# A change to a kernel

A Trainium2 kernel in raw Bass. Each change is traced through the code before it is run; then its result is given, and at the end why.

## The inputs

The reference program's inputs, by name, type and shape:

~~~text
x: float32 [4, 512, 128]
ctx_1024: float32 [4, 77, 128]
L0_attn_Wq: float32 [128, 128]
L0_attn_Wk: float32 [128, 128]
L0_attn_Wv: float32 [128, 128]
L0_attn_Wo: float32 [128, 128]
L0_xattn_Wq: float32 [128, 128]
L0_xattn_bq: float32 [128]
L0_xattn_Wk: float32 [128, 128]
L0_xattn_bk: float32 [128]
L0_xattn_Wv: float32 [128, 128]
L0_xattn_bv: float32 [128]
L0_xattn_Wo: float32 [128, 128]
L0_xattn_bo: float32 [128]
L0_ffn_gate_w: float32 [8, 128]
L0_ffn_w1: float32 [8, 128, 256]
L0_ffn_w2: float32 [8, 256, 128]
L0_ffn_w3: float32 [8, 128, 256]
L1_attn_Wq: float32 [128, 128]
L1_attn_Wk: float32 [128, 128]
L1_attn_Wv: float32 [128, 128]
L1_attn_Wo: float32 [128, 128]
L1_attn_bo: float32 [128]
L1_attn_proj: float32 [16, 32, 8]
L1_xattn_ln_gamma: float32 [128]
L1_xattn_ln_beta: float32 [128]
L1_xattn_w_q: float32 [128, 1024]
L1_xattn_w_kv: float32 [128, 2048]
L1_xattn_w_out: float32 [1024, 128]
L1_xattn_b_out: float32 [128]
L1_xattn_gate: float32 [1]
L1_ffn_scores: float32 [512, 8]
L1_ffn_expert_weights: float32 [512, 2]
L1_ffn_expert_indices: int32 [512, 2]
L1_ffn_w1: float32 [8, 128, 512]
L1_ffn_w2: float32 [8, 512, 128]
L1_ffn_bias: float32 [128]
L2_attn_Wq: float32 [1024, 128]
L2_attn_Wk: float32 [1024, 128]
L2_attn_Wv: float32 [1024, 128]
L2_attn_pre_proj: float32 [16, 16]
L2_attn_post_proj: float32 [16, 16]
L2_attn_mem_k: float32 [16, 64, 64]
L2_attn_mem_v: float32 [16, 64, 64]
L2_attn_Wout: float32 [128, 1024]
L2_attn_bout: float32 [128]
L2_xattn_w_q: float32 [128, 128]
L2_xattn_b_q: float32 [128]
L2_xattn_w_k: float32 [128, 128]
L2_xattn_b_k: float32 [128]
L2_xattn_w_v: float32 [128, 128]
L2_xattn_b_v: float32 [128]
L2_xattn_w_o: float32 [128, 128]
L2_xattn_b_o: float32 [128]
L2_ffn_wr: float32 [128, 8]
L2_ffn_br: float32 [8]
L2_ffn_w1: float32 [8, 128, 512]
L2_ffn_b1: float32 [8, 512]
L2_ffn_w2: float32 [8, 512, 128]
L2_ffn_b2: float32 [8, 128]
L3_attn_Wq: float32 [128, 128]
L3_attn_bq: float32 [128]
L3_attn_Wk: float32 [128, 128]
L3_attn_bk: float32 [128]
L3_attn_Wv: float32 [128, 128]
L3_attn_bv: float32 [128]
L3_attn_Wo: float32 [128, 128]
L3_attn_bo: float32 [128]
L3_attn_prior_lambda: float32 []
L3_xattn_Wq: float32 [128, 128]
L3_xattn_Wk: float32 [128, 128]
L3_xattn_Wv: float32 [128, 128]
L3_xattn_Wo: float32 [128, 128]
L3_xattn_bo: float32 [128]
L3_ffn_router_w: float32 [8, 128]
L3_ffn_experts_bias: float32 [8]
L3_ffn_w1: float32 [8, 128, 256]
L3_ffn_w3: float32 [8, 128, 256]
L3_ffn_w2: float32 [8, 256, 128]
L3_ffn_sw1: float32 [1, 128, 256]
L3_ffn_sw3: float32 [1, 128, 256]
L3_ffn_sw2: float32 [1, 256, 128]
~~~

## The kernel

This version passes the check below. Parts that the changes do not touch are left out, as marked.

~~~python
from contextlib import ExitStack
import numpy as np
import concourse.bass as bass
from concourse import mybir
F32 = mybir.dt.float32
I32 = mybir.dt.int32
ALU = mybir.AluOpType
ACT = mybir.ActivationFunctionType
AX = mybir.AxisListType.X
P = 128
D = 128
B = 4
S = 512
NT = S // P
NH = 16
SC = 77
E = 8
BANK = 512
# ... lines 19 to 21 left out
def columns(*pieces):
    at, out = 0, {}
# ... lines 24 to 43 left out
ROWS, NROWS = columns(("zero", D), ("x0_bv", D), ("x0_bo", D), ("a1_bo", D), ("x1_bo", D), ("f1_b", D), ("a2_bo", D),
# ... lines 45 to 48 left out
    def row(self, name, at=0, n=None):
# ... lines 50 to 62 left out
class Step:
# ... lines 64 to 72 left out
    def sb(self, name, shape, dt=F32):
        return self.ctx.enter_context(self.nc.sbuf_tensor(f"{name}_{self.index}", shape, dt))
    def ps(self, name, shape):
        return self.ctx.enter_context(self.nc.psum_tensor(f"{name}_{self.index}", shape, F32))
    def sem(self, name):
        s = self.ctx.enter_context(self.nc.semaphore(f"{name}_{self.index}", num=FIRST_SEM + len(self.sems)))
# ... lines 79 to 84 left out
def begin(core, index, step):
    nc = core.nc
    with nc.Block() as block:
        @block.sync
        def _(sp):
            k = core.order.index(index)
            if k + 1 < len(core.order):
                nxt = core.order[k + 1]
                sp.dma_start(core.arena[nxt % 2][:, 0:WIDTHS[nxt]], core.packed[nxt]).then_inc(core.arrived[nxt % 2], 16)
            sp.wait_ge(core.arrived[index % 2], 16 * (k // 2 + 1))
class Norm:
    def __init__(self, st, affine=False):
        self.st, self.affine = st, affine
# ... lines 98 to 146 left out
    def scalar(self, act, bank):
        act.wait_ge(self.turned, 1)
        act.activation(self.xnT[:], bank[:, 0:S], ACT.Copy).then_inc(self.xnT_ready, 1)
def normalise_first(core, name):
    with ExitStack() as ctx:
        st = Step(core, ctx, name, {})
        norm = Norm(st)
        done = st.sem("dve_done")
        with core.nc.Block() as block:
            @block.vector
            def _(dve):
                chain = Chain(dve, done)
                norm.statistics(dve, chain, core.X[:, 0])
                norm.normalise(dve, chain, core.X[:, 0])
            @block.gpsimd
            def _(pool):
                norm.gpsimd(pool)
        st.end_pass()
def self_attention(core, index, pieces, rows, rope):
    nc = core.nc
    dh = 8
# ... lines 168 to 172 left out
    with ExitStack() as ctx:
        st = Step(core, ctx, index, pieces)
        norm = Norm(st)
        QT, KT, VT = st.sb("QT", [P, S]), st.sb("KT", [P, S]), st.sb("VT", [P, S])
# ... lines 177 to 186 left out
        O, OT = st.sb("O", [P, NT, D]), st.sb("OT", [P, S])
        ps_s = st.ps("ps_s", [P, 3, BANK])
        ps_t = st.ps("ps_t", [P, 3, BANK])
        ps_o = st.ps("ps_o", [P, BANK])
# ... lines 191 to 196 left out
        o_ready, o_turned, oT_ready, out_made, v_turned, v_ready = (st.sem(n) for n in (
# ... lines 198 to 202 left out
        else:
            addend_v = addend
            with nc.Block() as block:
                @block.vector
                def _(dve):
                    gauss = st.piece("gauss").rearrange("p (t s) -> p t s", t=NT)
                    for t in range(NT):
                        dve.tensor_scalar(addend[:, t, :], gauss[:, t, :], st.piece("lam"), -1.0, ALU.mult, ALU.mult)
        def kept(engine, u):
            engine.wait_ge(kept_v if u % 2 else kept_a, u // 2 + 1)
        with nc.Fori(0, B) as b:
            with nc.Block() as block:
                @block.gpsimd
                def _(pool):
                    norm.gpsimd(pool)
                @block.tensor
                def _(pe):
                    norm.tensor(pe, ps_m)
                    pe.wait_ge(norm.xnT_ready, 1)
                    for name, bank in (("wk", ps_s[:, 1, :]), ("wq", ps_s[:, 0, :]), ("wv", ps_s[:, 2, :])):
                        pe.matmul(bank, st.piece(name), norm.xnT[:], start=True, stop=True).then_inc(qkv_made, 1)
# ... lines 224 to 265 left out
                    pe.wait_ge(oT_ready, 1)
# ... lines 267 to 271 left out
                def _(act):
                    norm.scalar(act, ps_m)
                    dest = (raw[:, 0, :], raw[:, 1, :]) if rope else (QT[:], KT[:])
                    for n, i in enumerate((1, 0)):
                        act.wait_ge(qkv_made, n + 1)
                        act.activation(dest[i], ps_s[:, i, :], ACT.Identity, bias=st.piece(("bq", "bk")[i])).then_inc(qkv_kept, 1)
                    act.wait_ge(qkv_made, 3)
                    act.activation(VT[:], ps_s[:, 2, :], ACT.Identity, bias=st.piece("bv")).then_inc(qkv_kept, 1)
                    for step in range(NU + KEEP):
                        u = step
                        if u < NU:
                            h, t = divmod(u, NT)
                            act.wait_ge(shifted, u + 1)
                            if u >= NPR:
                                act.wait_ge(turned, u - NPR + 1)
                            act.activation(pr[:, u % NPR, 0:width[t]], sc[:, u % NSC, 0:width[t]], ACT.Exp,
                                           bias=low[:, u:u + 1], scale=-1.0, accum_out=den[:, h, t:t + 1]).then_inc(exped, 1)
                        u = step - KEEP
                        if u >= 0 and u % 2 == 0:
                            act.wait_ge(turned, u + 1)
                            if u >= NPT:
                                act.wait_ge(weighted, u - NPT + 1)
                            n = width[u % NT]
                            act.activation(PTs[:, u % NPT, 0:n], ps_t[:, u % 3, 0:n], ACT.Copy).then_inc(kept_a, 1)
                    act.wait_ge(o_turned, 1)
                    act.activation(OT[:], ps_m[:], ACT.Copy).then_inc(oT_ready, 1)
                @block.vector
                def _(dve):
                    chain = Chain(dve, dve_done)
                    if rope:
# ... lines 302 to 308 left out
                        dve.tensor_tensor(QT[:], QT[:], rot[:, 0, :], ALU.add).then_inc(keys_ready, 1)
# ... lines 310 to 355 left out
def cross_attention(core, index, pieces, rows, dh):
    nc = core.nc
    NJ = NH * dh // P
# ... lines 359 to 362 left out
    with ExitStack() as ctx:
        st = Step(core, ctx, index, pieces)
        norm = Norm(st, affine=wide)
        cT = st.sb("cT", [P, SC])
        QT = st.sb("QT", [P, NJ, S])
        KM = st.sb("KM", [P, NH, SC])
        V = st.sb("V", [SC, NJ * P])
# ... lines 370 to 373 left out
        O, OT = st.sb("O", [P, 2, NJ * P]), st.sb("OT", [P, 2, NJ, P])
# ... lines 375 to 377 left out
        ps_o = st.ps("ps_o", [P, 2, BANK])
        dve_done = st.sem("dve_done")
        ctx_ready, q_made, q_kept, k_made, k_kept, v_made, v_kept = (st.sem(n) for n in (
# ... lines 381 to 383 left out
        weighted, o_ready, o_turned, oT_ready, out_made, added = (st.sem(n) for n in (
# ... lines 385 to 387 left out
        if wide:
            with nc.Block() as block:
                @block.scalar
                def _(act):
                    act.activation(gate[:], st.piece("gate"), ACT.Tanh)
        def weight(name, j):
            c, _ = pieces[name]
            return st.w[:, c + j * P:c + (j + 1) * P]
        NO = max(1, NJ // 4)
        with nc.Fori(0, B) as b:
            with nc.Block() as block:
                @block.gpsimd
                def _(pool):
                    norm.gpsimd(pool, 2 if wide else 1)
                @block.tensor
                def _(pe):
                    pe.wait_ge(ctx_ready, 1)
                    for j in range(NJ):
                        if j >= 2:
                            pe.wait_ge(k_kept, (j - 1) * (NH // NJ))
                        pe.matmul(ps_o[:, j % 2, 0:SC], weight("wk", j), cT[:], start=True, stop=True).then_inc(k_made, 1)
                    n = min(BANK, NJ * P)
                    c, _ = pieces["wv"]
# ... lines 411 to 416 left out
                    for j in range(NJ):
                        if j >= 2:
                            pe.wait_ge(q_kept, j - 1)
                        pe.matmul(ps_s[:, 2 + j % 2, :], weight("wq", j), norm.xnT[:], start=True, stop=True).then_inc(q_made, 1)
                    pe.wait_ge(k_kept, NH)
                    pe.wait_ge(v_kept, NJ * P // n)
                    pe.wait_ge(q_kept, NJ)
                    def scores(t):
                        if t >= 1:
                            pe.wait_ge(shifted, t)
                        for g in range(NH // G):
                            if wide:
                                for h in range(g * G, (g + 1) * G):
                                    ins = pe.matmul(ps_s[:, g, (h % G) * SC:(h % G + 1) * SC], QT[:, h // 2, t * P:(t + 1) * P],
                                                    KM[:, h, :], start=True, stop=True)
                            else:
                                ins = pe.matmul(ps_s[:, g, 0:G * SC], QT[:, 0, t * P:(t + 1) * P],
# ... lines 434 to 444 left out
                    def weigh(t):
# ... lines 446 to 448 left out
                        for h in range(NH):
                            at = h * dh
                            ins = pe.matmul(ps_o[:, at // BANK, at % BANK:at % BANK + dh], PTs[:, t % 2, h, :],
                                            V[:, at:at + dh], start=True, stop=True)
                        ins.then_inc(weighted, 1)
                    def project(t):
                        pe.wait_ge(o_ready, t + 1)
                        if t >= 1:
                            pe.wait_ge(added, t)
                        pe.wait_ge(kept, min(4 * (t + 2), 4 * NT))
                        for g in range(NO):
                            for j in range(g * 4, min((g + 1) * 4, NJ)):
                                ins = pe.transpose(ps_t[:, g, (j % 4) * P:(j % 4 + 1) * P], O[:, t % 2, j * P:(j + 1) * P], ident)
                        ins.then_inc(o_turned, 1)
                        pe.wait_ge(oT_ready, t + 1)
                        for j in range(NJ):
                            pe.matmul(ps_t[:, 0, 0:D], OT[:, t % 2, j, :], weight("wo", j), start=(j == 0), stop=False)
                        pe.matmul(ps_t[:, 0, 0:D], core.ones[:, :], core.row(rows["bo"]), start=False, stop=True).then_inc(out_made, 1)
                    scores(0)
                    for t in range(NT + 1):
                        if t < NT:
                            if t >= 2:
                                pe.wait_ge(added, t - 1)
# ... lines 472 to 480 left out
                def _(act):
                    act.activation(cT[:], core.ctxT[:, b], ACT.Copy).then_inc(ctx_ready, 1)
                    n = min(BANK, NJ * P)
                    for j in range(NJ * P // n):
                        act.wait_ge(v_made, j + 1)
                        act.activation(V[:, j * n:(j + 1) * n], ps_s[0:SC, j, 0:n], ACT.Copy).then_inc(v_kept, 1)
                    norm.scalar(act, ps_t[:, 0, :])
                    for j in range(NJ):
                        act.wait_ge(q_made, j + 1)
                        act.activation(QT[:, j, :], ps_s[:, 2 + j % 2, :], ACT.Identity, bias=st.piece("bq")[:, j:j + 1]).then_inc(q_kept, 1)
                    for t in range(NT + 1):
                        if t < NT:
                            act.wait_ge(shifted, t + 1)
                            if t >= 2:
                                act.wait_ge(turned, 4 * (t - 1))
                                act.wait_ge(summed, t - 1)
                            act.activation(pr[:, t % 2], sc[:, t % 2], ACT.Exp, scale=scale).then_inc(exped, 1)
                            for g in range(NH // G):
                                act.wait_ge(turned, 4 * t + g + 1)
                                if t >= 2:
                                    act.wait_ge(weighted, t - 1)
                                act.activation(PTs[:, t % 2, g * G:(g + 1) * G, :].rearrange("p h s -> p (h s)"),
                                               ps_t[0:SC, (4 * t + g) % 2, :], ACT.Copy).then_inc(kept, 1)
                        if t >= 1:
                            act.wait_ge(o_turned, t)
                            for g in range(NO):
                                m = min(4, NJ)
                                ins = act.activation(OT[:, (t - 1) % 2, g * 4:g * 4 + m, :].rearrange("p j s -> p (j s)"),
                                                     ps_t[:, g, 0:m * P], ACT.Copy)
                            ins.then_inc(oT_ready, 1)
                @block.vector
                def _(dve):
                    chain = Chain(dve, dve_done)
                    for j in range(NJ):
                        dve.wait_ge(k_made, j + 1)
                        for h in range(j * (NH // NJ), (j + 1) * (NH // NJ)):
                            dve.tensor_scalar(KM[:, h, :], ps_o[:, j % 2, 0:SC], st.piece("bk")[:, j:j + 1],
# ... lines 518 to 530 left out
                    def normalise(t):
# ... lines 532 to 539 left out
                        src = ps_o[:].rearrange("p c n -> p (c n)")[:, 0:NJ * P].rearrange("p (h d) -> p h d", h=NH)
                        dve.tensor_tensor(O[:, t % 2].rearrange("p (h d) -> p h d", h=NH), src,
                                          rden[:, t, :].unsqueeze(2).to_broadcast([P, NH, dh]), ALU.mult).then_inc(o_ready, 1)
                    shift(0)
                    for t in range(NT + 1):
# ... lines 545 to 552 left out
                        if t >= 1:
                            x = core.X[:, b, t - 1, :]
                            dve.wait_ge(out_made, t)
                            if wide:
                                dve.scalar_tensor_tensor(x, ps_t[:, 0, 0:D], gate[:], x, ALU.mult, ALU.add).then_inc(added, 1)
                            else:
                                dve.tensor_tensor(x, ps_t[:, 0, 0:D], x, ALU.add).then_inc(added, 1)
            st.end_pass()
def feed_forward(core, index, pieces, routing):
# ... lines 562 to 569 left out
    with ExitStack() as ctx:
        st = Step(core, ctx, index, pieces)
        norm = Norm(st)
        hT = st.sb("hT", [P, 2, NK, S])
        act_h = st.sb("act_h", [P, 2, S])
# ... lines 575 to 587 left out
        routed, lx_ready, ex_ready, up_made, act_made, hid_ready, down_made, added = (st.sem(n) for n in (
            "routed", "lx_ready", "ex_ready", "up_made", "act_made", "hid_ready", "down_made", "added"))
        begin(core, index, st)
        def w_up(name, e, k):
            c, _ = pieces[name]
            return st.w[:, c + (e * NK + k) * P:c + (e * NK + k + 1) * P]
        with nc.Fori(0, passes) as b:
            with nc.Block() as block:
                @block.gpsimd
                def _(pool):
                    norm.gpsimd(pool, 0 if given else 1)
                @block.tensor
                def _(pe):
                    norm.tensor(pe, ps_r)
                    pe.wait_ge(norm.xnT_ready, 1)
                    if not given:
                        c, _ = pieces["router"]
# ... lines 605 to 619 left out
                    def down(e):
                        pe.wait_ge(hid_ready, (e + 1) * NK)
                        if e >= 2:
                            pe.wait_ge(added, NT * (e - 1))
# ... lines 624 to 638 left out
                def _(act):
                    norm.scalar(act, ps_r)
                    if routing in ("softmax2", "top2softmax"):
                        act.wait_ge(lx_ready, 1)
                        act.activation(e_x[:], e_x[:], ACT.Exp).then_inc(ex_ready, 1)
                    for e in range(NE):
                        for k in range(NK):
                            i = e * NK + k
                            act.wait_ge(up_made, i + 1)
                            if gated:
                                if i >= 2:
                                    act.wait_ge(hid_ready, i - 1)
                                act.activation(act_h[:, i % 2, :], ps_a[:, i % 2, :], ACT.Silu).then_inc(act_made, 1)
                            else:
                                if e >= 2:
                                    act.wait_ge(down_made, e - 1)
                                bias = st.piece("b1")[:, i:i + 1] if "b1" in pieces else 0.0
                                act.activation(hT[:, e % 2, k, :], ps_a[:, i % 2, :], ACT.Gelu, bias=bias).then_inc(hid_ready, 1)
                @block.vector
                def _(dve):
# ... lines 659 to 718 left out
                    def accumulate(e):
                        dve.wait_ge(down_made, e + 1)
                        for t in range(NT):
                            x = core.X[:, b, t, :]
                            if e >= 1:
                                dve.wait_ge(added, NT * (e - 1) + t + 1)
                            dve.scalar_tensor_tensor(x, ps_y[:, e % 2, t * D:(t + 1) * D], cw[:, t, e:e + 1], x,
                                                     ALU.mult, ALU.add).then_inc(added, 1)
# ... lines 727 to 742 left out
        if given:
            with nc.Block() as block:
                @block.tensor
                def _(pe):
                    pe.matmul(ps_r[:, 0:D], core.ones[:, :], core.row("f1_b"), start=True, stop=True).then_inc(routed, 1)
                @block.vector
                def _(dve):
                    dve.wait_ge(routed, 1)
                    x = core.X[:].rearrange("p b t d -> p (b t) d")
                    dve.tensor_tensor(x, ps_r[:, 0:D].unsqueeze(1).to_broadcast([P, B * NT, D]), x, ALU.add)
# ... lines 753 to 755 left out
def favor_attention(core, index):
    nc = core.nc
    pieces = FAVOR
    dh, M = 8, 32
# ... lines 760 to 762 left out
    with ExitStack() as ctx:
        st = Step(core, ctx, index, pieces)
        norm = Norm(st)
        proj = st.sb("proj", [P, NH, M])
        qkT = st.sb("qkT", [P, 2, S])
        sq = st.sb("sq", [P, 2, S])
# ... lines 769 to 776 left out
        O, OT = st.sb("O", [P, NT, D]), st.sb("OT", [P, S])
# ... lines 778 to 781 left out
        ps_o = st.ps("ps_o", [P, 2, BANK])
# ... lines 783 to 787 left out
        q_turned, qT_ready, weighted, o_ready, o_turned, oT_ready, out_made = (st.sem(n) for n in (
            "q_turned", "qT_ready", "weighted", "o_ready", "o_turned", "oT_ready", "out_made"))
        ident = core.const("ident")
        begin(core, index, st)
        with nc.Block() as block:
            @block.vector
            def _(dve):
                for h in range(NH):
                    dve.tensor_scalar(proj[:, h, :], st.piece("proj"), core.const("head8")[:, h:h + 1], None, ALU.mult)
                for t in range(NT):
                    dve.memset(V1[:, t, D:D + 1], 1.0)
        with nc.Fori(0, B) as b:
            with nc.Block() as block:
                @block.gpsimd
                def _(pool):
                    norm.gpsimd(pool)
                @block.tensor
                def _(pe):
                    norm.tensor(pe, ps_t)
                    pe.wait_ge(norm.xnT_ready, 1)
                    for name, bank in (("wk", ps_f[:, 0, :]), ("wq", ps_f[:, 1, :]), ("wv", ps_k[:, 0, :])):
                        pe.matmul(bank, st.piece(name), norm.xnT[:], start=True, stop=True).then_inc(qkv_made, 1)
# ... lines 810 to 833 left out
                    for t in range(NT):
# ... lines 835 to 845 left out
                        for j in range(NF):
                            ins = pe.matmul(ps_o[:, t % 2, 0:D + NH], phT[:, t % 2, j, :], KV[:, j, :],
# ... lines 848 to 853 left out
                    pe.wait_ge(oT_ready, 1)
                    for t in range(NT):
                        pe.matmul(ps_n[:, t * D:(t + 1) * D], OT[:, t * P:(t + 1) * P], st.piece("wo"), start=True, stop=False)
# ... lines 857 to 859 left out
                def _(act):
                    norm.scalar(act, ps_t)
                    scale = float(dh) ** -0.5
                    for i in range(2):
                        act.wait_ge(qkv_made, i + 1)
                        act.activation(qkT[:, i, :], ps_f[:, i, :], ACT.Copy, scale=scale).then_inc(qkv_kept, 1)
                        act.activation(sq[:, i, :], ps_f[:, i, :], ACT.Square, scale=scale).then_inc(qkv_kept, 1)
                    act.wait_ge(qkv_made, 3)
                    act.activation(O[:].rearrange("p t d -> p (t d)"), ps_k[:, 0, :], ACT.Copy).then_inc(qkv_kept, 1)
                    act.wait_ge(v_turned, 1)
                    act.activation(V1[:, :, 0:D], ps_t[:].rearrange("p (t d) -> p t d", t=NT), ACT.Copy).then_inc(v_ready, 1)
                    for u in range(2 * NT):
                        act.wait_ge(shifted, u + 1)
                        if u >= 2:
                            act.wait_ge(phi_ready, u - 1)
                        act.activation(ph[:, u % 2, :], sh[:, u % 2, :], ACT.Exp).then_inc(exped, 1)
                    for t in range(NT):
                        act.wait_ge(q_turned, t + 1)
                        if t >= 2:
                            act.wait_ge(weighted, t - 1)
                        act.activation(phT[:, t % 2].rearrange("p j s -> p (j s)"), ps_t[:], ACT.Copy).then_inc(qT_ready, 1)
                    act.wait_ge(o_turned, 1)
                    act.activation(OT[:], ps_t[:], ACT.Copy).then_inc(oT_ready, 1)
                @block.vector
                def _(dve):
# ... lines 885 to 918 left out
                    for t in range(NT):
                        dve.wait_ge(weighted, t + 1)
                        chain.done(dve.tensor_scalar(rden[:, t, :], ps_o[:, t % 2, D:D + NH], EPS, None, ALU.add))
# ... lines 922 to 924 left out
                        dve.tensor_tensor(O[:, t, :].rearrange("p (h d) -> p h d", h=NH), ps_o[:, t % 2, 0:D].rearrange("p (h d) -> p h d", h=NH),
                                          rden[:, t, :].unsqueeze(2).to_broadcast([P, NH, dh]), ALU.mult).then_inc(o_ready, 1)
# ... lines 927 to 929 left out
            st.end_pass()
def talking_attention(core, index):
    nc = core.nc
    pieces = TALK
    dh, NM, TOP = 64, 64, 64
    NJ = NH * dh // P
    Q = 64
# ... lines 937 to 947 stand in the diff
        return (NUNIT - q) % NUNIT
    def rows_of(q, c):
        return NM if c == NT else max(0, min(P, Q * (unit(q) + 1) - P * c))
    def chunks(q):
        return [c for c in range(NC) if rows_of(q, c)]
    def width(g):
        return NM + Q * unit(g // NG) + R * (g % NG + 1)
# ... lines 955 to 966 stand in the diff
        A = st.sb("A", [P, 4, NM + S])
# ... lines 968 to 976 stand in the diff
        ps_o = st.ps("ps_o", [P, BANK])
        ps_x = st.ps("ps_x", [P, BANK])
        dve_done = st.sem("dve_done")
        made, kept, qk_made, st_kept, turned, s_kept, mixed, m_kept = (st.sem(n) for n in (
            "made", "kept", "qk_made", "st_kept", "turned", "s_kept", "mixed", "m_kept"))
        step = (st.sem("step_even"), st.sem("step_odd"))
        nb_ready, exped, chosen, cleared, post_ready, back, at_kept = (st.sem(n) for n in (
            "nb_ready", "exped", "chosen", "cleared", "post_ready", "back", "at_kept"))
        weighted, oT_ready, out_made, added, q_made, q_kept = (st.sem(n) for n in (
            "weighted", "oT_ready", "out_made", "added", "q_made", "q_kept"))
        ident = core.const("ident")
        begin(core, index, st)
# ... lines 989 to 997 stand in the diff
            cs = chunks(g // NG)
            return [cs[:4], cs[4:]] if len(cs) > 4 else [cs]
        def back_before(g):
            return sum(len(back_parts(x)) for x in range(g))
        def v_parts(n):
            return [n] if n < 2 * NT else []
        def st_parts(n):
            q, k = n // NG + 1, n % NG
            if q >= NUNIT:
                return []
            first = NG - len(chunks(q))
            return [(q, k - first)] if k >= first else []
        def q_made_by(n):
            return 1 + sum(1 for x in range(min(n, NGROUP)) for _, i in st_parts(x) if i == 0)
        def outputs_by(n):
            return max(0, (n - LAG_M + 1) // NG)
        def st_done(n):
            return st_before(1) + sum(len(st_parts(x)) for x in range(n))
        with nc.Fori(0, B) as b:
            with nc.Block() as block:
                @block.gpsimd
                def _(pool):
                    def bias(g):
                        pool.wait_ge(step[g % 2], STEPS * (g // 2) + 2)
                        if g >= 4:
                            pool.wait_ge(exped, g - 3)
                        pool.tensor_scalar(nb[:, g % 4:g % 4 + 1], top[:, g % 4, 0, 0:1], -scale, 0.0, ALU.mult,
                                           ALU.add).then_inc(nb_ready, 1)
                    def clear(g):
                        w, wu = width(g), NM + Q * (unit(g // NG) + 1)
                        if w < wu:
                            if g >= 4:
                                pool.wait_ge(back, back_before(g - 3))
                            pool.memset(A[:, g % 4, w:wu], 0.0).then_inc(cleared, 1)
                    def weights(g):
                        pool.wait_ge(chosen, g + 1)
                        if g >= 4:
                            pool.wait_ge(back, back_before(g - 3))
                        pool.tensor_scalar(post[:, g % 4, :], st.piece("post"), rden[:, g % 4:g % 4 + 1], 0.0, ALU.mult,
                                           ALU.add).then_inc(post_ready, 1)
                    for g in range(0, NGROUP, 2):
                        for part in (bias, clear, weights):
                            part(g)
                            part(g + 1)
                        if g == NORM_AT:
                            norm.gpsimd(pool)
                @block.tensor
                def _(pe):
                    norm.tensor(pe, ps_x)
                    pe.wait_ge(norm.xnT_ready, 1)
                    for i in range(NJ):
                        if i >= 2:
                            pe.wait_ge(kept, i - 1)
                        c = wcol["wk"] + i * P
                        pe.matmul(ps_c[:, i % 2, :], st.w[:, c:c + P], norm.xnT[:], start=True, stop=True).then_inc(made, 1)
                    def values(i):
                        t, half = divmod(i, 2)
                        c = wcol["wv"] + half * BANK
                        pe.matmul(ps_c[:, 0, :], norm.xnT[:, t * P:(t + 1) * P], st.w[:, c:c + BANK],
# ... lines 1057 to 1063 stand in the diff
                                            norm.xnT[:, unit(q) * Q:(unit(q) + 1) * Q], start=True, stop=True)
                        ins.then_inc(q_made, 1)
# ... lines 1066 to 1078 stand in the diff
                        cs = chunks(q)
                        pe.wait_ge(st_kept, st_before(q + 1))
                        if g >= 1:
                            pe.wait_ge(s_kept, 2 * g)
                        for c in cs:
                            r = rows_of(q, c)
                            out = ps_t[:, 1, 0:NM] if c == NT else ps_t[:, 0, c * P:c * P + r]
                            ins = pe.transpose(out, ST[0:r, q % 2, c, k].rearrange("p h r -> p (h r)"), ident[0:r, 0:r])
                        ins.then_inc(turned, 1)
                    def mix(g):
# ... lines 1089 to 1092 left out
                        pe.matmul(ps_m[:, 1, 0:NM], st.piece("pre"), S1[:, g % 2, 0:NM], start=True, stop=True)
                        pe.matmul(ps_m[:, 0, 0:w - NM], st.piece("pre"), S1[:, g % 2, NM:w], start=True, stop=True).then_inc(mixed, 1)
                    def mix_back(g):
                        q = g // NG
                        pe.wait_ge(post_ready, g + 1)
                        if g % NG != NG - 1:
                            pe.wait_ge(cleared, g + 1 - g // NG)
                        for i, part in enumerate(back_parts(g)):
                            n = back_before(g) + i
                            if n >= 2:
                                pe.wait_ge(at_kept, n - 1)
                            for x, c in enumerate(part):
                                r = rows_of(q, c)
                                cols = slice(0, NM) if c == NT else slice(NM + c * P, NM + c * P + r)
                                ins = pe.matmul(ps_c[0:r, n % 2, x * P:(x + 1) * P], A[:, g % 4, cols], post[:, g % 4, :],
# ... lines 1108 to 1126 stand in the diff
                            pe.matmul(out, OT[:, j, :], st.w[:, c:c + D], start=(j == 0), stop=False)
                        pe.matmul(out, core.ones[:, 0:Q], core.row("a2_bo"), start=False, stop=True).then_inc(out_made, 1)
                    pe.wait_ge(kept, NJ)
                    for n in range(len(chunks(0))):
                        pe.wait_ge(st_kept, n)
                        unit_scores(0, n, 0)
                    for n in range(NGROUP + LAG_M):
# ... lines 1134 to 1136 left out
                        g = n - LAG_M
                        if g >= 0:
                            pe.wait_ge(st_kept, st_done(n))
                            pe.wait_ge(kept, NJ + min(2 * NT, n))
                            mix_back(g)
                            if g % NG == NG - 1:
                                unit_out(g // NG)
                        for i in v_parts(n):
                            pe.wait_ge(st_kept, st_done(n))
                            pe.wait_ge(kept, NJ + i)
                            if g >= 0:
                                pe.wait_ge(at_kept, back_before(g + 1))
                            values(i)
                        for q, i in st_parts(n):
                            pe.wait_ge(st_kept, st_done(n))
                            pe.wait_ge(kept, NJ + min(2 * NT, n + 1))
                            if g >= 0:
                                pe.wait_ge(at_kept, back_before(g + 1))
                            unit_scores(q, i, n)
                @block.scalar
                def _(act):
                    norm.scalar(act, ps_x)
                    for i in range(NJ):
                        act.wait_ge(made, i + 1)
                        act.activation(KT[:, i, :], ps_c[:, i % 2, :], ACT.Copy).then_inc(kept, 1)
                    def keep_values(i):
                        t, half = divmod(i, 2)
                        act.wait_ge(made, NJ + i + 1)
                        act.activation(V[:, t, half * BANK:(half + 1) * BANK], ps_c[:, 0, :], ACT.Copy).then_inc(kept, 1)
# ... lines 1166 to 1179 stand in the diff
                        if g >= 2:
                            act.wait_ge(mixed, g - 1)
                        act.activation(S1[:, g % 2, 0:NM], ps_t[:, 1, 0:NM], ACT.Copy).then_inc(s_kept, 1)
                        act.activation(S1[:, g % 2, NM:w], ps_t[:, 0, 0:w - NM], ACT.Copy).then_inc(s_kept, 1)
                        act.wait_ge(mixed, g + 1)
                        if g >= NDT:
                            act.wait_ge(chosen, g - NDT + 1)
                        act.activation(Dt[:, g % NDT, 0:NM], ps_m[:, 1, 0:NM], ACT.Copy).then_inc(m_kept, 1)
                        act.activation(Dt[:, g % NDT, NM:w], ps_m[:, 0, 0:w - NM], ACT.Copy).then_inc(m_kept, 1)
                    def exponentials(g):
# ... lines 1190 to 1193 left out
                        act.activation(Ex[:, g % 3, 0:w], Dt[:, g % NDT, 0:w], ACT.Exp, bias=nb[:, g % 4:g % 4 + 1],
                                       scale=scale).then_inc(exped, 1)
                    def keep_back(g):
                        q, k = divmod(g, NG)
                        for i, part in enumerate(back_parts(g)):
                            n = back_before(g) + i
# ... lines 1200 to 1202 left out
                            full = [x for x, c in enumerate(part) if rows_of(q, c) == P]
                            rest = [x for x, c in enumerate(part) if rows_of(q, c) != P]
                            src = ps_c[:, n % 2, :].rearrange("p (c h r) -> p c h r", c=4, h=NH)
# ... lines 1206 to 1209 left out
                            for r, c, x, m in todo:
                                for y in range(m):
                                    ins = act.activation(AT[0:r, c + y, :, k * R:(k + 1) * R], src[0:r, x + y], ACT.Copy)
                            ins.then_inc(at_kept, 1)
                    for n in range(len(chunks(0))):
                        keep_unit(0, n)
                    for n in range(NGROUP + LAG_M):
                        if n < NGROUP:
                            keep_scores(n)
                        if 0 <= n - LAG_E < NGROUP:
                            exponentials(n - LAG_E)
                        g = n - LAG_M
                        if g >= 0:
# ... lines 1223 to 1229 stand in the diff
                            keep_unit(q, i)
                @block.vector
                def _(dve):
                    chain = Chain(dve, dve_done)
                    def residual(q):
                        rows = slice(64 * (unit(q) % 2), 64 * (unit(q) % 2) + 64)
                        x = core.X[rows, b, unit(q) // 2, :]
                        dve.wait_ge(out_made, q + 1)
                        dve.tensor_tensor(x, ps_x[rows, 0:D], x, ALU.add).then_inc(added, 1)
                    def prepare(g):
                        w = width(g)
                        dve.wait_ge(m_kept, 2 * (g + 1))
                        own = Dt[:, g % NDT, w - R:w]
# ... lines 1243 to 1245 left out
                    def largest(g, r):
                        src = Dt[:, g % NDT, 0:width(g)] if r == 0 else W[:, g % 2, 0:width(g)]
                        dve.wait_ge(step[g % 2], STEPS * (g // 2) + 2 * r + 1)
                        ins = dve.max(top[:, g % 4, r, :], src).then_inc(step[g % 2], 1)
                    def take_out(g, r):
                        src = Dt[:, g % NDT, 0:width(g)] if r == 0 else W[:, g % 2, 0:width(g)]
                        dve.wait_ge(step[g % 2], STEPS * (g // 2) + 2 * r + 2)
                        dve.match_replace(W[:, g % 2, 0:width(g)], top[:, g % 4, r, :], src, -BIG).then_inc(step[g % 2], 1)
                    def choose(g):
# ... lines 1255 to 1257 left out
                        if g >= 4:
                            dve.wait_ge(back, back_before(g - 3))
                            dve.wait_ge(post_ready, g - 3)
                        dve.scalar_tensor_tensor(A[:, g % 4, 0:w], Dt[:, g % NDT, 0:w], top[:, g % 4, ROUNDS - 1, 7:8],
# ... lines 1262 to 1266 left out
                    for g in range(0, NGROUP, 2):
# ... lines 1268 to 1280 left out
                        if (g + 2) % NG == 0 and g >= NG:
                            residual(g // NG - 1)
# ... lines 1283 to 1285 left out
                    residual(NUNIT - 1)
            st.end_pass()
def build(nc, ins, out):
    core = Core()
    core.nc = nc
    core.order = list(SUBLAYERS)
    core.packed = {i: ins[f"w{i}"] for i in core.order}
    with ExitStack() as ctx:
        def sb(name, shape, dt=F32):
            return ctx.enter_context(nc.sbuf_tensor(name, shape, dt))
# ... lines 1296 to 1300 left out
        core.rows = sb("rows", [1, NROWS])
# ... lines 1302 to 1308 left out
        with nc.Block() as block:
            @block.sync
            def _(sp):
                first = core.order[0]
                sp.dma_start(core.X[:].rearrange("p b t d -> p (b t d)"), ins["x"]).then_inc(loaded, 16)
                sp.dma_start(core.consts[:], ins["consts"]).then_inc(loaded, 16)
                sp.dma_start(core.arena[first % 2][:, 0:WIDTHS[first]], core.packed[first]).then_inc(core.arrived[first % 2], 16)
                sp.dma_start(core.rows[:], ins["rows"]).then_inc(loaded, 16)
                sp.dma_start(core.ctxT[:].rearrange("p b s -> p (b s)"), ins["ctxT"]).then_inc(loaded, 16)
                sp.dma_start(core.indices[:].rearrange("p t k -> p (t k)"), ins["indices"]).then_inc(loaded, 16)
                sp.wait_ge(loaded, 5 * 16)
            @block.vector
            def _(dve):
                dve.memset(core.ones[:], 1.0)
# ... lines 1323 to 1325 left out
        with nc.Block() as block:
            @block.sync
            def _(sp):
                sp.dma_start(out, core.X[:].rearrange("p b t d -> p (b t d)")).then_inc(stored, 16)
                sp.wait_ge(stored, 16)
# ... lines 1331 to 1344 left out
def _tokens(x):
    return x.reshape(-1, P, x.shape[-1]).transpose(1, 0, 2).reshape(P, -1)
def _pack(pieces, given):
    total = max(c + n for c, n in pieces.values())
    out = np.zeros((P, total), np.float32)
    for name, (c, n) in pieces.items():
        if name in given:
# ... lines 1352 to 1360 stand in the diff
def _constants():
    p = np.arange(P)
    consts = _pack(CONST, {
        "ident": np.eye(P, dtype=np.float32),
        "head8": (p[:, None] // 8 == np.arange(NH)[None]).astype(np.float32),
        "head64": (p[:, None] // 64 == np.arange(NH)[None] % 2).astype(np.float32),
        "expert_no": np.broadcast_to(np.arange(E, dtype=np.float32), (P, E)),
# ... lines 1368 to 1370 left out
    pos = np.arange(S, dtype=np.float32)
# ... lines 1372 to 1376 left out
    k = np.arange(S, dtype=np.float32)[None, None]
    causal = np.where(k > q, BIG, 0.0).astype(np.float32)
    gauss = np.zeros((P, NT, S), np.float32)
# ... lines 1380 to 1383 left out
def _layouts(a):
# ... lines 1385 to 1405 left out
    ins = {
# ... lines 1407 to 1411 left out
                            "blk": favor_blocks, "blkh": favor_heads}),
        "w4": _pack(ATT64, {"wq": a["L1_xattn_w_q"], "wk": kv[:, :1024], "wv": kv[:, 1024:], "wo": tiles(a["L1_xattn_w_out"]),
                            "gamma": spread(a["L1_xattn_ln_gamma"]), "beta": spread(a["L1_xattn_ln_beta"]),
                            "gate": spread(a["L1_xattn_gate"])}),
        "w5": _pack(FF1, {"w1": up(a["L1_ffn_w1"]), "w2": down(a["L1_ffn_w2"]),
                          "weights": _tokens(a["L1_ffn_expert_weights"])}),
        "w6": _pack(TALK, {"wq": a["L2_attn_Wq"].T, "wk": a["L2_attn_Wk"].T, "wv": a["L2_attn_Wv"].T,
# ... lines 1419 to 1425 stand in the diff
        "w9": _pack(SELF_PRIOR, {**att("L3_attn_", cap, "bq", "bk", "bv"), "gauss": gauss,
                                 "lam": np.broadcast_to(a["L3_attn_prior_lambda"].reshape(1, 1), (P, 1))}),
        "w10": _pack(ATT8, att("L3_xattn_", cap)),
        "w11": _pack(FF3, {k: (up if k != "w2" else down)(np.concatenate([a["L3_ffn_" + k], a["L3_ffn_s" + k]]))
                           for k in ("w1", "w3", "w2")} | {"router": a["L3_ffn_router_w"].T}),
    }
    rows = np.zeros((1, NROWS), np.float32)
    for name, source in (("x0_bv", "L0_xattn_bv"), ("x0_bo", "L0_xattn_bo"), ("a1_bo", "L1_attn_bo"), ("x1_bo", "L1_xattn_b_out"),
# ... lines 1434 to 1437 left out
        rows[0, c:c + n] = a[source].reshape(-1)
    ins |= {"x": _tokens(a["x"]), "consts": consts, "rows": rows, "ctxT": a["ctx_1024"].transpose(2, 0, 1).reshape(P, -1),
            "indices": _tokens(a["L1_ffn_expert_indices"])}
    return ins
def kernel(**inputs):
# ... lines 1443 to 1447 left out
    ins = {k: nc.dram_tensor(f"{k}_dram", v.shape, mybir.dt.from_np(v.dtype), kind="ExternalInput").ap()
           for k, v in used.items()}
# ... lines 1450 to 1452 left out
    return np.ascontiguousarray(r.results[0]["out_dram"].reshape(P, B, NT, D).transpose(1, 2, 0, 3).reshape(B, S, D))
~~~

## The check

Each version is built for the chip and then run in the instruction-level simulator with its race detector on. The run must end, and the outputs must be finite and agree with the reference within bounds. A version can fail by a data race, a semaphore race, a deadlock, NaN or inf, wrong values, a read of memory that it has not written, or a refusal by the build. The simulator fills memory that was never written with NaN and refuses most reads of bytes that still belong to an earlier tile.

## Change 1, to the kernel above

~~~diff
--- before.py
+++ after.py
@@ -937,11 +937,11 @@
     R = 8
     NUNIT, NG = S // Q, Q // R
     NGROUP = NUNIT * NG
-    LAG_E, LAG_M = 3, 6
+    LAG_E, LAG_M = 2, 4
     scale = float(dh) ** -0.5
     ROUNDS = TOP // 8
     STEPS = 1 + ROUNDS + ROUNDS - 1 + 1
-    NDT = 6
+    NDT = 5
     NORM_AT = 40
     NC = NT + 1
     def unit(q):
@@ -955,12 +955,15 @@
     with ExitStack() as ctx:
         st = Step(core, ctx, index, pieces)
         norm = Norm(st)
-        QT = st.sb("QT", [P, 2, NJ, Q])
+        QB = st.sb("QB", [P, 2, NJ, 2, Q])
         KT = st.sb("KT", [P, NJ, S])
         spare = core.arena[(index + 1) % 2][:, NATT8:ARENA]
         V = spare[:, 0:NT * NJ * P].rearrange("p (t n) -> p t n", t=NT)
         W = spare[:, NT * NJ * P:NT * NJ * P + 2 * (NM + S)].rearrange("p (a n) -> p a n", a=2)
         S1 = spare[:, NT * NJ * P + 2 * (NM + S):NT * NJ * P + 4 * (NM + S)].rearrange("p (a n) -> p a n", a=2)
+        at = NT * NJ * P + 4 * (NM + S)
+        post = spare[:, at:at + 4 * P].rearrange("p (a n) -> p a n", a=4)
+        OT = spare[:, at + 4 * P:at + 4 * P + NJ * Q].rearrange("p (j s) -> p j s", j=NJ)
         ST = st.sb("ST", [P, 2, NC, NG, NH, R])
         Dt = st.sb("Dt", [P, NDT, NM + S])
         Ex = st.sb("Ex", [P, 3, NM + S])
@@ -968,9 +971,7 @@
         top = st.sb("top", [P, 4, ROUNDS, 8])
         nb = st.sb("nb", [P, 4])
         den, rden = st.sb("den", [P, 2]), st.sb("rden", [P, 4])
-        post = st.sb("post", [P, 4, P])
         AT = st.sb("AT", [P, NC, NH, Q])
-        OT = st.sb("OT", [P, NJ, Q])
         ps_t = st.ps("ps_t", [P, 2, BANK])
         ps_m = st.ps("ps_m", [P, 2, BANK])
         ps_c = st.ps("ps_c", [P, 2, BANK])
@@ -989,9 +990,12 @@
         print("SBUF left", nc.sbuf_bytes_remaining() if callable(nc.sbuf_bytes_remaining) else nc.sbuf_bytes_remaining)
         wcol = {n: pieces[n][0] for n in pieces}
         memk = st.piece("memk").rearrange("p (j m) -> p j m", j=NJ)
-        def keys(par, j, c, n):
-            rows = slice(64 * par, 64 * par + 64)
-            return memk[rows, j, :] if c == NT else KT[rows, j, c * P:c * P + n]
+        def keys(j, c, n):
+            return memk[:, j, :] if c == NT else KT[:, j, c * P:c * P + n]
+        with nc.Block() as block:
+            @block.vector
+            def _(dve):
+                dve.memset(QB[:], 0.0)
         def st_before(q):
             return sum(len(chunks(x)) for x in range(q))
         def back_parts(g):
@@ -1057,7 +1061,7 @@
                                   start=True, stop=True).then_inc(made, 1)
                     def queries(q, n):
                         if n > 0:
-                            pe.wait_ge(oT_ready, outputs_by(n))
+                            pe.wait_ge(oT_ready, 4 * outputs_by(n))
                         for j in range(NJ):
                             c = wcol["wq"] + j * P
                             ins = pe.matmul(ps_o[:, j * Q:(j + 1) * Q], st.w[:, c:c + P],
@@ -1066,13 +1070,12 @@
                     def unit_scores(q, n, at):
                         if n == 0:
                             queries(q, at)
-                            pe.wait_ge(q_kept, q + 1)
+                            pe.wait_ge(q_kept, 2 * (q + 1))
                         c = chunks(q)[n]
                         r = rows_of(q, c)
                         for j in range(NJ):
-                            for par in range(2):
-                                ins = pe.matmul(ps_c[0:r, par, j * Q:(j + 1) * Q], keys(par, j, c, r),
-                                                QT[64 * par:64 * par + 64, q % 2, j, :], start=True, stop=True)
+                            ins = pe.matmul(ps_c[0:r, j // 4, (j % 4) * P:(j % 4 + 1) * P], keys(j, c, r),
+                                            QB[:, q % 2, j].rearrange("p a s -> p (a s)"), start=True, stop=True)
                         ins.then_inc(qk_made, 1)
                     def turn(g):
                         q, k = divmod(g, NG)
@@ -1108,19 +1111,20 @@
                                                 start=True, stop=True)
                             ins.then_inc(back, 1)
                     def unit_out(q):
-                        pe.wait_ge(q_kept, min(NUNIT, q_made_by((q + 1) * NG - 1 + LAG_M)))
-                        pe.wait_ge(at_kept, back_before((q + 1) * NG))
+                        pe.wait_ge(q_kept, 2 * q_made_by((q + 1) * NG - 1 + LAG_M))
+                        if q >= 1:
+                            pe.wait_ge(added, q)
                         cs = chunks(q)
-                        for k in range(NH):
+                        for j in range(NJ):
+                            bank = ps_o if j < 4 else ps_x
                             for n, c in enumerate(cs):
                                 r = rows_of(q, c)
-                                v = st.w[0:r, wcol["memv"] + k * dh:wcol["memv"] + (k + 1) * dh] if c == NT else V[0:r, c, k * dh:(k + 1) * dh]
-                                ins = pe.matmul(ps_o[64 * (k % 2):64 * (k % 2) + 64, (k // 2) * Q:(k // 2 + 1) * Q], v,
-                                                AT[0:r, c, k, :], start=(n == 0), stop=(n == len(cs) - 1))
+                                v = st.w[0:r, wcol["memv"] + j * P:wcol["memv"] + (j + 1) * P] if c == NT else V[0:r, c, j * P:(j + 1) * P]
+                                ins = pe.matmul(bank[:, (j % 4) * P:(j % 4 + 1) * P], v,
+                                                AT[0:r, c, 2 * j:2 * j + 2, :].rearrange("p h s -> p (h s)"),
+                                                start=(n == 0), stop=(n == len(cs) - 1))
                         ins.then_inc(weighted, 1)
-                        pe.wait_ge(oT_ready, q + 1)
-                        if q >= 1:
-                            pe.wait_ge(added, q)
+                        pe.wait_ge(oT_ready, 4 * (q + 1))
                         out = ps_x[64 * (unit(q) % 2):64 * (unit(q) % 2) + 64, 0:D]
                         for j in range(NJ):
                             c = wcol["wo"] + j * D
@@ -1166,14 +1170,17 @@
                     def keep_unit(q, n):
                         if n == 0:
                             act.wait_ge(q_made, q + 1)
-                            act.activation(QT[:, q % 2].rearrange("p j s -> p (j s)"), ps_o[:], ACT.Copy).then_inc(q_kept, 1)
+                            made_q = ps_o[:].rearrange("p (j s) -> p j s", j=NJ)
+                            for par in range(2):
+                                rows = slice(64 * par, 64 * par + 64)
+                                act.activation(QB[rows, q % 2, :, par, :], made_q[rows], ACT.Copy).then_inc(q_kept, 1)
                         c = chunks(q)[n]
                         r = rows_of(q, c)
                         act.wait_ge(qk_made, st_before(q) + n + 1)
                         if q >= 2:
                             act.wait_ge(turned, (q - 1) * NG)
                         act.activation(ST[0:r, q % 2, c].rearrange("p k h r -> p h k r"),
-                                       ps_c[0:r].rearrange("p a (j k r) -> p (a j) k r", j=NJ, k=NG), ACT.Copy).then_inc(st_kept, 1)
+                                       ps_c[0:r].rearrange("p a (h k r) -> p (a h) k r", h=NJ, k=NG), ACT.Copy).then_inc(st_kept, 1)
                     def keep_scores(g):
                         w = width(g)
                         act.wait_ge(turned, g + 1)
@@ -1223,7 +1230,12 @@
                             keep_back(g)
                             if g % NG == NG - 1:
                                 act.wait_ge(weighted, g // NG + 1)
-                                act.activation(OT[:].rearrange("p j s -> p (j s)"), ps_o[:], ACT.Copy).then_inc(oT_ready, 1)
+                                for half, bank in enumerate((ps_o, ps_x)):
+                                    o = bank[:].rearrange("p (j a s) -> p j a s", j=4, a=2)
+                                    for par in range(2):
+                                        rows = slice(64 * par, 64 * par + 64)
+                                        act.activation(OT[rows, 4 * half:4 * half + 4, :], o[rows, :, par, :],
+                                                       ACT.Copy).then_inc(oT_ready, 1)
                         for i in v_parts(n):
                             keep_values(i)
                         for q, i in st_parts(n):
@@ -1352,9 +1364,8 @@
             a = given[name]
             out[:a.shape[0], c:c + n] = a.reshape(a.shape[0], n)
     return out
-def _spread_heads(w, heads):
+def _spread_heads(w):
     out = np.zeros((NH, 8, NH, 8), np.float32)
-    w = w[heads]
     for i in range(8):
         out[:, i, :, i] = w
     return out.reshape(P, P)
@@ -1419,7 +1430,7 @@
                            "wo": tiles(a["L2_attn_Wout"].T),
                            "memk": a["L2_attn_mem_k"].reshape(8, 2, 64, 64).transpose(1, 3, 0, 2).reshape(P, 512),
                            "memv": a["L2_attn_mem_v"].transpose(1, 0, 2).reshape(64, 1024),
-                           "pre": _spread_heads(a["L2_attn_pre_proj"], [*range(0, NH, 2), *range(1, NH, 2)]), "post": _spread_heads(a["L2_attn_post_proj"], list(range(NH)))}),
+                           "pre": _spread_heads(a["L2_attn_pre_proj"]), "post": _spread_heads(a["L2_attn_post_proj"])}),
         "w7": _pack(ATT8, att("L2_xattn_", low, "b_q", "b_k")),
         "w8": _pack(FF2, {"w1": up(a["L2_ffn_w1"]), "w2": down(a["L2_ffn_w2"]), "router": a["L2_ffn_wr"],
                           "b1": a["L2_ffn_b1"].reshape(E, 4, P).transpose(2, 0, 1).reshape(P, -1)}),
~~~

### Trace

1. The diff, hunk by hunk.
 - Constants: `LAG_E, LAG_M` go from 3, 6 to 2, 4; `NDT` from 6 to 5, so `Dt` has five slots.
 - Buffers: `QT` becomes `QB` [P,2,8,2,64]; `post` and `OT` move into `spare`.
 - `keys` loses `par`; a new block zeroes `QB`.
 - `queries`: the wait becomes `4 * outputs_by(n)`.
 - `unit_scores`: `q_kept` counts two per unit; one matmul of K=128 per j, to bank `j // 4` of `ps_c`.
 - `unit_out`: the waits before the matmuls change; outputs go to `ps_o` and `ps_x`; `oT_ready` is counted in fours.
 - ACT `keep_unit`: two copies into `QB`, an axis renamed in the view of `ps_c`. ACT OT copy: four copies from two banks.
 - Host: `pre` is no longer permuted by head.

2. Lags and `NDT`. NUNIT = 8, NG = 8, NGROUP = 64. Does a smaller lag close a cycle? `keep_scores(g)` needs `chosen` at g-4. At ACT n=11 that is 7, so group 6. Its pair (6,7) needs `exped` of groups 6 and 7, issued at n=8 and n=9, before n=11. At n=13 group 8 is needed; pair (8,9) has its exponentials at n=10 and 11. At n=63 it is group 58, whose pair (58,59) has them by n=61. `choose(g+1)` needs `back` through group g-3, which PE makes at n=g+1, while exponentials(g+1) come at n=g+3. No cycle appears. Slot g%5 is rewritten only after group g-5 is chosen. The exact waits of `exponentials` and the line that raises `chosen` are left out.

3. Space and `spare`. `QB` takes 2·8·2·64·4 = 8192 bytes where `QT` took 4096. `Dt` gives back 576·4 = 2304, `post` 2048, `OT` 2048. Private SBUF shrinks by 2304 bytes. `spare` now needs 4096 + 2304 + 512 + 512 = 7424 columns; `ARENA` and `NATT8` are left out, so that total cannot be formed. `post` begins where `S1` ends, and `OT` begins after `post`'s 512 columns, so they do not overlap.

4. `QB`. Who writes the zero halves? `dve.memset(QB[:], 0.0)`, in a block that ends before the batch loop. ACT then writes only rows 64·par with index par. The other halves stay zero for all batches. Overwriting `QB[:, 0]` for unit 2 waits for `q_made` 3, which PE raises after unit 0's score matmuls; the Trainium skill (TensorE) states that matmuls start and complete in program order. Closed.

5. Score layout. Column (j%4)·128 + par·64 + s of bank j//4 gives head 2j+par when read as `(a h)` with h=8. That is the natural head order, so the unpermuted `pre` matches. Each matmul writes 128 columns within one bank, and `ps_c` is guarded by the `st_kept`, `kept` and `at_kept` waits in the main loop.

6. `q_kept` and `oT_ready` counts. `unit_scores` waits 2(q+1) and ACT increments twice per unit. `outputs_by(11)` = (11-3)//8 = 1, and `unit_out(0)` falls at n = 7+4 = 11, before that trip's queries. Four copies raise `oT_ready` to 4, matching `4 * outputs_by`. At n=11, `q_made_by(11)` counts x=3 only, giving 2, and the wait is 4. At q=7 it is 1+7 = 8, wait 16; the dropped `min` changes nothing.

7. `ps_x`. Does the value product trample the preceding residual? `pe.wait_ge(added, q)` now stands before the matmuls; residual(q-1) has read by then. The output projection into `ps_x` follows `pe.wait_ge(oT_ready, 4 * (q + 1))`, after all four copies. residual(0) stands in the pair g=14, which PE does not block before n=19. The last one, q=7 at n=67, needs residual(6), in pair 62. Closed.

8. OT. `bank` column (j%4)·128 + a·64 + s holds both heads' rows against both heads' weights. ACT takes rows 64·par with a=par, the matching diagonal. Values are right if AT is right.

9. The removed wait. The old `unit_out` held `pe.wait_ge(at_kept, back_before((q + 1) * NG))`; the new one does not. Which other line orders ACT's writes of `AT` before PE's reads? At n=11, PE runs `mix_back(7)`, then `unit_out(0)` at once. Unit 0 has two chunks (64 rows of c=0, and the memory), so each group has one part, and `back_before(8)` = 8. Inside `mix_back(7)` the part number is n=7, so the wait is `at_kept >= 6`: only groups 0 to 5 are known to be copied. After that come `q_kept >= 4`, raised by ACT at its n=3 trip, and no `added` wait for q=0. The matmul then reads `AT[0:r, c, 2 * j:2 * j + 2, :]`, all 64 columns, including 48:56 and 56:64 for groups 6 and 7.

10. Could group 7's copy be ordered by anything else? ACT's `keep_back(7)` writes `AT[0:r, c + y, :, k * R:(k + 1) * R]` with k=7, a copy from the `ps_c` bank that `mix_back(7)` fills just before on PE. PE goes straight from that matmul to `unit_out(0)`, with only the `q_kept` wait between. The `at_kept` waits at `back_before(g + 1)` stand in the main loop after `unit_out`, before `values` and `unit_scores`, hence too late. For q=1, `added >= 1` is residual(0) at the pair g=14; it says nothing about `keep_back(15)` at ACT n=19. With two parts per group there, the last part's wait still leaves the newest copies outstanding. Engines order only through semaphores, as the Trainium skill (architecture) states. So an ACT write and a PE read of `AT` have nothing between them, in every unit and batch.

11. Weighing. The uncovered `AT` accesses occur on every schedule from the first unit of the first batch. PE would probably read before ACT writes, giving stale or unwritten bytes, so a report of an unwritten read, NaN or wrong values is the alternative face of the same fault. With the race detector on, the missing order should be reported as a data race. Nothing earlier in the run appears faulty; the arena width is the only unseen build risk. The forecast is a data race on `AT` between ACT's `keep_back` and PE's `unit_out`.

Verdict before the run: it fails with a data race (chance of passing: 4 in 100).

### Result

The version read memory that it had not written, or went out of bounds.

~~~text
RuntimeError: Attempt to read data for sbuf tensor AT_6 (id: 114) accessed memory that's partially uninitialized
~~~

## Trying a fix

Step 9 found it: `AT_6`, the `AT` of sublayer 6, is read partly uninitialized by `unit_out(0)` because the change dropped the full `at_kept` wait. The retained waits cannot cover the newest parts, so a repair must restore that count before the products.

~~~diff
--- before.py
+++ after.py
@@ -1113,4 +1113,5 @@
                     def unit_out(q):
                         pe.wait_ge(q_kept, 2 * q_made_by((q + 1) * NG - 1 + LAG_M))
+                        pe.wait_ge(at_kept, back_before((q + 1) * NG))
                         if q >= 1:
                             pe.wait_ge(added, q)
~~~

For unit 0 the restored wait asks for 8 parts, which `keep_back(7)` completes before ACT waits on `weighted`, so order is supplied without a cycle in the printed lines. ACT at n=11 still needs the exponentials of group 9; the printed DVE and Pool code lets them come first. Remaining risks are left-out waits under the shorter lags and values in the new `QB` and `OT` layouts, which the early stop may have hidden. A pass is likely. Chance of passing: 91 in 100.

The patched version passed the check.

The pass confirms that the restored wait removes the refused read and that the shorter lags and new layouts hold under this check; the patched version was not run on a chip. The patch cures the fault: PE waits for the copies it reads. No other printed place needs the same mend.

## Why change 1 failed

The rule that decides the case is that a reader on one engine must wait for the last write of another engine to the bytes it reads. It comes from the code's own counts and from the Trainium skill's architecture page: engines synchronise only through semaphores. Before the change, the wait at the head of `unit_out` supplied this order. A chip would be harmed: PE could multiply stale bytes, left by an earlier unit or batch or by whatever held that SBUF before.

The trace in hindsight. Steps 9 and 10 found the cause. The count in step 9 is that of the `at_kept` wait alone: if the left-out lines make `mix(11)` wait for `keep_scores(11)` before `mix_back(7)`, group 6's copy is ordered too, because ACT runs `keep_back(6)` before `keep_scores(11)`. Group 7's copy stays uncovered either way. Step 11 went wrong in its forecast: "the missing order should be reported as a data race." It assumed, without checking, that the race report would come before the refused read, although the same step says PE would probably read first and names "unwritten bytes" as the alternative.

The printed code pointed to the read. In batch 0, unit 0 is the first to fill `AT`, and no earlier write of it is printed. PE goes straight on to its products, while ACT still has to see the `back` increment and copy. The check refuses a read of unwritten memory, so that outcome can come at the first read. The patched version passed, which bears out the step's remark that nothing else appeared faulty, the unseen arena width included.

To carry over. When a change rewrites a consumer's waits, check that some wait still orders the last producer copies before the read, because a two-buffer wait in the loop before it leaves the newest copies uncovered. If the missing wait guards a buffer's first fill and the reader can get there first, an unwritten read may be reported before a race.
